# A change to a kernel

A Trainium2 kernel in Tile for eight cores. Each change is traced through the code before it is run; then its result is given, and at the end why.

## The inputs

From the reference program:

~~~python
kernel_name = 'mk_vit_tower_d1_tok_img256_94b556'
~~~

The reference program's inputs, by name, type and shape, before any split over the cores:

~~~text
x: bfloat16 [8, 3, 512, 512]
L0_tok_Wp: bfloat16 [768, 256]
L0_tok_bp: bfloat16 [256]
L0_tok_W1: bfloat16 [2, 256]
L0_tok_b1: bfloat16 [256]
L0_tok_W2: bfloat16 [256, 256]
L0_tok_b2: bfloat16 [256]
L0_attn_ln_gamma: bfloat16 [256]
L0_attn_ln_beta: bfloat16 [256]
L0_attn_W_qkv: bfloat16 [768, 256]
L0_attn_W_gate: bfloat16 [256, 256]
L0_attn_b_gate: bfloat16 [256]
L0_attn_W_final: bfloat16 [256, 256]
L0_attn_b_final: bfloat16 [256]
L0_ffn_W1: bfloat16 [256, 1024]
L0_ffn_b1: bfloat16 [1024]
L0_ffn_Wg: bfloat16 [1024, 8]
L0_ffn_bg: bfloat16 [8]
L0_ffn_Wd: bfloat16 [8, 1024, 256]
L0_ffn_bd: bfloat16 [8, 256]
~~~

## The kernel

This version passes the check below.

~~~python
import concourse.bass as bass
import concourse.tile as tile
from concourse import mybir
from concourse.masks import make_identity
from concourse.kernels.custom_comms.mesh import tile_mesh_allgather_device
AF = mybir.ActivationFunctionType
ALU = mybir.AluOpType
AX = mybir.AxisListType
ET = mybir.EngineType
BF = mybir.dt.bfloat16
F32 = mybir.dt.float32
F16 = mybir.dt.float16
I32 = mybir.dt.int32
U16 = mybir.dt.uint16
PSUM = bass.MemoryType.PSUM
EPS = 1e-5
L_LO, L_HI = 1e-20, 1e30
def HTs16(t):
    return t[:].bitcast(F16).rearrange("p a (t r) -> p a t r", r=2)
def input_shard_spec():
    return {"x": (("core_a", "core_b", "hbm"), None, None, None)}
def kernel(tc, ins, outs):
    nc = tc.nc
    out = outs[0]
    const = tc.alloc_tile_pool(name="const", bufs=1)
    V, S, G, PE = nc.vector, nc.scalar, nc.gpsimd, nc.tensor
    S.preload_act_table_set("natural_log_exp_and_others")
    xpool = tc.alloc_tile_pool(name="xpool", bufs=1)
    wps = xpool.tile([96, 8, 256], BF, name="wps")
    wsrc = ins["L0_tok_Wp"].rearrange("(c py m s) d -> s (c py) m d", c=3, py=16, m=8, s=2)
    xs = xpool.tile([96, 32, 512], BF, name="xs")
    xin = ins["x"]
    def load_x(ch):
        for s in range(2):
            for c in range(3):
                p0 = s * 48 + c * 16
                src = xin[0, c].rearrange("(i py) w -> py i w", py=16)[:, ch * 8:(ch + 1) * 8, s:512]
                (nc.sync if s == 0 else nc.scalar).dma_start(out=xs[p0:p0 + 16, ch * 8:(ch + 1) * 8, 0:512 - s], in_=src)
    for s in range(2):
        nc.sync.dma_start(out=wps[s * 48:(s + 1) * 48], in_=wsrc[s])
    load_x(0)
    wqkv = xpool.tile([128, 8, 256], BF, name="wqkv")
    nc.scalar.dma_start(out=wqkv[:, 0:6, :], in_=ins["L0_attn_W_qkv"].rearrange("(a p) c -> p a c", p=128))
    nc.scalar.dma_start(out=wqkv[:, 6:8, :], in_=ins["L0_attn_W_gate"].rearrange("(a p) c -> p a c", p=128))
    load_x(1)
    load_x(2)
    load_x(3)
    vrows = const.tile([32, 128], BF, name="vrows")
    G.memset(vrows[:], 0.0)
    r = 0
    cols = {}
    for nm, src, n in [("w1", ins["L0_tok_W1"], 4), ("b1", ins["L0_tok_b1"], 2),
                       ("gam", ins["L0_attn_ln_gamma"], 2), ("bet", ins["L0_attn_ln_beta"], 2),
                       ("bg", ins["L0_attn_b_gate"], 2), ("fb1", ins["L0_ffn_b1"], 8)]:
        G.dma_start(out=vrows[r:r + n, :], in_=(src.rearrange("k (c p) -> (k c) p", p=128) if len(src.shape) > 1 else src.rearrange("(c p) -> c p", p=128)))
        cols[nm] = r
        r += n
    rows = const.tile([2, 256], BF, name="rows")
    bfin = const.tile([1, 256], BF, name="bfin")
    w2 = xpool.tile([128, 2, 256], BF, name="w2")
    G.dma_start(out=w2[:], in_=ins["L0_tok_W2"].rearrange("(a p) c -> p a c", p=128))
    G.dma_start(out=rows[0:1, :], in_=ins["L0_tok_bp"].rearrange("(o d) -> o d", o=1))
    G.dma_start(out=rows[1:2, :], in_=ins["L0_tok_b2"].rearrange("(o d) -> o d", o=1))
    wfn = xpool.tile([128, 2, 256], BF, name="wfn")
    G.dma_start(out=wfn[:], in_=ins["L0_attn_W_final"].rearrange("(a p) c -> p a c", p=128))
    G.dma_start(out=bfin[:], in_=ins["L0_attn_b_final"].rearrange("(o d) -> o d", o=1))
    ffw1 = const.tile([128, 2, 1024], BF, name="ffw1")
    nc.sync.dma_start(out=ffw1[:], in_=ins["L0_ffn_W1"].rearrange("(a p) c -> p a c", p=128))
    ffwg = const.tile([128, 8, 8], BF, name="ffwg")
    nc.sync.dma_start(out=ffwg[:], in_=ins["L0_ffn_Wg"].rearrange("(a p) c -> p a c", p=128))
    ffbg = const.tile([1, 8], BF, name="ffbg")
    nc.sync.dma_start(out=ffbg[:], in_=ins["L0_ffn_bg"].rearrange("(o d) -> o d", o=1))
    ffbd = const.tile([1, 8, 256], BF, name="ffbd")
    nc.sync.dma_start(out=ffbd[:], in_=ins["L0_ffn_bd"].rearrange("(o e) d -> o e d", o=1))
    ffwd = const.tile([128, 8, 8, 256], BF, name="ffwd")
    wdsrc = ins["L0_ffn_Wd"].rearrange("e (k p) d -> p e k d", p=128)
    for k in range(4):
        nc.sync.dma_start(out=ffwd[:, 2 * k:2 * k + 2], in_=wdsrc[:, 2 * k:2 * k + 2])
    ident = const.tile([128, 128], BF, name="ident")
    make_identity(nc, ident[:])
    id16 = const.tile([128, 128], F16, name="id16")
    V.tensor_copy(id16[:], ident[:])
    ones = const.tile([2, 128], BF, name="ones")
    V.memset(ones[:], 1.0)
    onec = const.tile([128, 1], F32, name="onec")
    V.memset(onec[:], 1.0)
    eps1 = const.tile([128, 2], F32, name="eps1")
    V.memset(eps1[:, 0:1], EPS)
    V.memset(eps1[:, 1:2], EPS * EPS)
    kw = dict(allow_small_or_imprecise_dtypes=True)
    w8 = const.tile([128, 8], F32, name="w8")
    G.iota(w8[:], pattern=[[-1, 8]], base=8, channel_multiplier=0, **kw)
    m128 = const.tile([128, 8], F32, name="m128")
    G.iota(m128[:], pattern=[[128, 8]], base=0, channel_multiplier=0, **kw)
    tokv = const.tile([128, 8], F32, name="tokv")
    G.iota(tokv[:], pattern=[[128, 8]], base=-1024, channel_multiplier=1, **kw)
    pcol = const.tile([128, 1], F32, name="pcol")
    G.iota(pcol[:], pattern=[[0, 1]], base=0, channel_multiplier=1, **kw)
    s15 = const.tile([1, 15], F32, name="s15")
    G.iota(s15[:], pattern=[[1, 15]], base=0, channel_multiplier=0, **kw)
    iq = const.tile([128, 128], F16, name="iq")
    G.iota(iq[:], pattern=[[0, 8], [1, 16]], base=0, channel_multiplier=0, **kw)
    i16 = const.tile([128, 120], F16, name="i16")
    G.iota(i16[:], pattern=[[1, 120]], base=0, channel_multiplier=0, **kw)
    su = const.tile([128, 128], F16, name="su")
    G.iota(su[:], pattern=[[1, 128]], base=0, channel_multiplier=0, **kw)
    V.tensor_scalar(out=su[:], in0=su[:], scalar1=pcol[:, 0:1], scalar2=None, op0=ALU.is_gt)
    on16 = const.tile([128, 128], F16, name="on16")
    V.memset(on16[:], 1.0)
    M1 = const.tile([128, 9, 8], F16, name="M1")
    V.memset(M1[:], 0.0)
    hh = const.tile([128, 8, 256], F32, name="hh")
    n1s = const.tile([128, 8, 256], F16, name="n1s")
    nrm = xpool.tile([128, 2, 1024], F16, name="nrm")
    n1T = xpool.tile([128, 2, 1024], F16, name="n1T")
    qT = const.tile([128, 2, 1024], F16, name="qT")
    kT = const.tile([128, 2, 1024], F16, name="kT")
    gT = const.tile([128, 2, 1024], F16, name="gT")
    vv = const.tile([128, 8, 256], F16, name="vv")
    aT = const.tile([128, 2, 1024], F16, name="aT")
    wT = xpool.tile([128, 2, 1024], BF, name="wT")
    wfT = const.tile([128, 2, 256], BF, name="wfT")
    pv = const.tile([128, 32], F32, name="pv")
    hid = xpool.tile([128, 2, 1024], F16, name="hid")
    with tc.tile_pool(name="psT", bufs=2, space=PSUM) as psT, \
         tc.tile_pool(name="psE", bufs=3, space=PSUM) as psE, \
         tc.tile_pool(name="psQ", bufs=3, space=PSUM) as psQ, \
         tc.tile_pool(name="wk", bufs=3) as wk, \
         tc.manual_schedule(engines={ET.Activation}):
        pt = psT.tile([128, 1024], BF, name="pt")
        PE.transpose(pt[:, 0:32], vrows[:, :], ident[0:32, 0:32])
        V.tensor_copy(pv[:], pt[:, 0:32])
        hbg = const.tile([128, 2], F32, name="hbg")
        V.tensor_scalar(out=hbg[:], in0=pv[:, cols["bg"]:cols["bg"] + 2], scalar1=0.5, scalar2=None, op0=ALU.mult)
        gidx = wk.tile([128, 32], F32, name="gidx")
        G.iota(gidx[:], pattern=[[1, 32]], base=0, channel_multiplier=0, allow_small_or_imprecise_dtypes=True)
        V.tensor_scalar(out=gidx[:], in0=gidx[:], scalar1=1.0 / 31.0, scalar2=None, op0=ALU.mult)
        for c in range(2):
            pa = wk.tile([128, 32], F32, name="pa")
            pb = wk.tile([128, 32], F32, name="pb")
            V.tensor_scalar(out=pa[:], in0=gidx[:], scalar1=pv[:, cols["w1"] + c:cols["w1"] + c + 1],
                            scalar2=pv[:, cols["b1"] + c:cols["b1"] + c + 1], op0=ALU.mult, op1=ALU.add)
            V.tensor_scalar(out=pb[:], in0=gidx[:], scalar1=pv[:, cols["w1"] + 2 + c:cols["w1"] + 3 + c],
                            scalar2=None, op0=ALU.mult)
            tmp = wk.tile([128, 32, 32], F32, name="postmp")
            V.tensor_tensor(out=tmp[:], in0=pa[:].unsqueeze(2).to_broadcast([128, 32, 32]),
                            in1=pb[:].unsqueeze(1).to_broadcast([128, 32, 32]), op=ALU.add)
            V.tensor_scalar(out=hid[:, c, :], in0=tmp[:].rearrange("p a b -> p (a b)"), scalar1=0.0, scalar2=None, op0=ALU.max)
        for c in range(2):
            pt = psT.tile([128, 1024], BF, name="pt")
            for a in range(8):
                PE.transpose(pt[:, a * 128:(a + 1) * 128], wqkv[:, a, c * 128:(c + 1) * 128], ident[:])
            S.copy(wT[:, c, :], pt[:])
        pt = psT.tile([128, 1024], BF, name="pt")
        for c in range(2):
            for a in range(2):
                PE.transpose(pt[:, c * 256 + a * 128:c * 256 + (a + 1) * 128], wfn[:, a, c * 128:(c + 1) * 128], ident[:])
        V.tensor_scalar(out=wfT[:].rearrange("p a b -> p (a b)"), in0=pt[:, 0:512], scalar1=0.5, scalar2=None, op0=ALU.mult)
        gates = []
        for half in range(2):
            ptn = psT.tile([128, 1024], F16, name="pt")
            pt1 = psT.tile([128, 1024], F16, name="pt")
            for pr in range(2):
                mv = wk.tile([128, 2, 2], F32, name="mv")
                for u in range(2):
                    t4 = pr * 2 + u
                    T = half * 4 + t4
                    pe = psE.tile([128, 256], F32, name="pe")
                    for c in range(2):
                        PE.matmul(pe[:], lhsT=hid[:, c, T * 128:(T + 1) * 128], rhs=w2[:, c, :], start=(c == 0), stop=False)
                    PE.matmul(pe[:], lhsT=ones[0:2, 0:128], rhs=rows[0:2, :], start=False, stop=False)
                    for m in range(8):
                        lhsT = xs[:, T * 4:(T + 1) * 4, :].rearrange("p i (j x) -> p (i j) x", x=16)[:, :, 2 * m]
                        PE.matmul(pe[:], lhsT=lhsT, rhs=wps[:, m, :], start=False, stop=(m == 7))
                    st = wk.tile([128, 6], F32, name="st")
                    V.bn_stats(st[:], pe[:])
                    V.bn_aggr(mv[:, u, :], st[:])
                    S.copy(hh[:, T, :], pe[:])
                ln = wk.tile([128, 2, 2], F32, name="ln")
                S.activation(out=ln[:, 0, :], in_=mv[:, :, 1], func=AF.Ln, scale=1.0, bias=eps1[:, 0:1])
                S.activation(out=ln[:, 1, :], in_=mv[:, :, 1], func=AF.Ln, scale=1.0 + EPS, bias=eps1[:, 1:2])
                rs = wk.tile([128, 2, 2], F32, name="rs")
                S.activation(out=rs[:], in_=ln[:], func=AF.Exp, scale=-0.5)
                for u in range(2):
                    t4 = pr * 2 + u
                    T = half * 4 + t4
                    n12 = wk.tile([128, 256], F16, name="n12")
                    V.tensor_scalar(out=n12[:], in0=hh[:, T, :], scalar1=mv[:, u, 0:1], scalar2=rs[:, 1, u:u + 1], op0=ALU.subtract, op1=ALU.mult)
                    V.tensor_scalar(out=n1s[:, T, :], in0=hh[:, T, :], scalar1=mv[:, u, 0:1], scalar2=rs[:, 0, u:u + 1], op0=ALU.subtract, op1=ALU.mult)
                    for c in range(2):
                        PE.transpose(ptn[:, c * 512 + t4 * 128:c * 512 + (t4 + 1) * 128], n12[:, c * 128:(c + 1) * 128], id16[:])
                        PE.transpose(pt1[:, c * 512 + t4 * 128:c * 512 + (t4 + 1) * 128], n1s[:, T, c * 128:(c + 1) * 128], id16[:])
            hs = slice(half * 512, half * 512 + 512)
            for c in range(2):
                V.tensor_scalar(out=nrm[:, c, hs], in0=ptn[:, c * 512:(c + 1) * 512],
                                scalar1=pv[:, cols["gam"] + c:cols["gam"] + c + 1],
                                scalar2=pv[:, cols["bet"] + c:cols["bet"] + c + 1], op0=ALU.mult, op1=ALU.add)
            for g in range(2):
                for kind, dst in (("q", qT), ("k", kT)):
                    base = (0 if kind == "q" else 256) + g * 128
                    pq = psQ.tile([128, 512], F32, name="pq")
                    for c in range(2):
                        PE.matmul(pq[:], lhsT=wT[:, c, base:base + 128], rhs=nrm[:, c, hs], start=(c == 0), stop=(c == 1))
                    if kind == "q":
                        S.mul(dst[:, g, hs], pq[:], 32 ** -0.5)
                    else:
                        V.tensor_copy(dst[:, g, hs], pq[:])
            for c in range(2):
                S.copy(n1T[:, c, hs], pt1[:, c * 512:(c + 1) * 512])
            for t4 in range(4):
                T = half * 4 + t4
                pq = psQ.tile([128, 512], F32, name="pq")
                for c in range(2):
                    PE.matmul(pq[:, 0:256], lhsT=nrm[:, c, T * 128:(T + 1) * 128], rhs=wT[:, c, 512:768], start=(c == 0), stop=(c == 1))
                V.tensor_copy(vv[:, T, :], pq[:, 0:256])
        for half in range(2):
            hs = slice(half * 512, half * 512 + 512)
            for g in range(2):
                pq = psQ.tile([128, 512], F32, name="pq")
                for c in range(2):
                    PE.matmul(pq[:], lhsT=wT[:, c, 768 + g * 128:768 + (g + 1) * 128], rhs=n1T[:, c, hs], start=(c == 0), stop=(c == 1))
                S.activation(out=gT[:, g, hs], in_=pq[:], func=AF.Tanh, scale=0.5, bias=hbg[:, g:g + 1])
    xpool.release()
    Lall = const.tile([128, 2, 8, 4], F32, name="Lall")
    with tc.tile_pool(name="psS", bufs=3, space=PSUM, reuse_waits="tile") as psS, \
         tc.tile_pool(name="psO", bufs=1, space=PSUM, reuse_waits="tile") as psO, \
         tc.tile_pool(name="ep", bufs=12) as ep, \
         tc.tile_pool(name="sm", bufs=4) as sm, \
         tc.manual_schedule(engines={ET.PE, ET.Activation}):
        Es, accs, vss = {}, {}, {}
        def pv_mm(g, it, j):
            if (g, it) not in vss:
                rL = sm.tile([128, 4], F32, name="rL")
                V.reciprocal(rL[:], Lall[:, g, it, :])
                vs = sm.tile([128, 4, 32], BF, name="vs")
                V.tensor_tensor(out=vs[:], in0=vv[:, it, g * 128:(g + 1) * 128].rearrange("p (h d) -> p h d", h=4),
                                in1=rL[:].unsqueeze(2).to_broadcast([128, 4, 32]), op=ALU.mult)
                vss[(g, it)] = vs
            for h in range(4):
                PE.matmul(accs[g][32 * h:32 * h + 32, j * 512:(j + 1) * 512], lhsT=vss[(g, it)][:, h, :],
                          rhs=Es[(g, it, h)][:, j * 512:(j + 1) * 512], start=(it == 0), stop=(it == 7))
        def finish(g):
            V.scalar_tensor_tensor(out=aT[:, g, :], in0=gT[:, g, :], scalar=1.0, in1=accs[g][:], op0=ALU.add, op1=ALU.mult)
        for n in range(64):
            g, it, h = n // 32, (n // 4) % 8, n % 4
            hp = slice(32 * h, 32 * h + 32)
            sp = psS.tile([128, 1024], F32, name="sp")
            for j in range(2):
                PE.matmul(sp[:, j * 512:(j + 1) * 512], lhsT=qT[hp, g, it * 128:(it + 1) * 128],
                          rhs=kT[hp, g, j * 512:(j + 1) * 512], start=True, stop=True)
            E = ep.tile([128, 1024], BF, name="E")
            S.activation(out=E[:], in_=sp[:], func=AF.Exp, accum_out=Lall[:, g, it, h:h + 1])
            Es[(g, it, h)] = E
            if h >= 2 and n >= 4:
                g0, i0 = (n // 4 - 1) // 8, (n // 4 - 1) % 8
                if i0 == 0 and h == 2:
                    accs[g0] = psO.tile([128, 1024], F32, name="acc")
                pv_mm(g0, i0, h - 2)
                if i0 == 7 and h == 3:
                    finish(g0)
        pv_mm(1, 7, 0)
        pv_mm(1, 7, 1)
        finish(1)
    flag = const.tile([1, 1], I32, name="flag")
    with tc.tile_pool(name="psF", bufs=1, space=PSUM, reuse_waits="tile") as psF, \
         tc.tile_pool(name="fk", bufs=1) as fk:
        Lf = Lall[:].rearrange("p a b c -> p (a b c)")
        cl = fk.tile([128, 64], F32, name="cl")
        V.tensor_scalar(out=cl[:], in0=Lf, scalar1=L_LO, scalar2=L_HI, op0=ALU.max, op1=ALU.min)
        V.tensor_tensor(out=cl[:], in0=cl[:], in1=Lf, op=ALU.not_equal)
        bad = fk.tile([128, 1], F32, name="bad")
        V.tensor_reduce(out=bad[:], in_=cl[:], axis=AX.X, op=ALU.max)
        pf = psF.tile([1, 1], F32, name="pf")
        PE.matmul(pf[:], lhsT=bad[:], rhs=onec[:], start=True, stop=True)
        V.tensor_copy(flag[:], pf[:])
    fv = nc.values_load(flag[0:1, 0:1], min_val=0, max_val=128)
    with tc.If(fv > 0):
        with tc.tile_pool(name="fps", bufs=1, space=PSUM) as fps, tc.tile_pool(name="fb", bufs=1) as fb:
            for g in range(2):
                zz = fb.tile([128, 512], BF, name="zz")
                V.memset(zz[:], 0.0)
                acc = fps.tile([128, 1024], F32, name="facc")
                for j in range(2):
                    PE.matmul(acc[:, j * 512:(j + 1) * 512], lhsT=zz[:, 0:128], rhs=zz[:], start=True, stop=True)
                oacc = fb.tile([128, 1024], F32, name="oacc")
                V.tensor_copy(oacc[:], acc[:])
                with tc.For_i(0, 8) as it:
                    qs = fb.tile([128, 128], F16, name="qs")
                    V.tensor_copy(qs[:], qT[:, g, bass.ds(it * 128, 128)])
                    vsl = fb.tile([128, 128], F16, name="vsl")
                    V.tensor_copy(vsl[:], vv[:, bass.ds(it, 1), g * 128:(g + 1) * 128].rearrange("p o c -> p (o c)"))
                    fL = fb.tile([128, 4], F32, name="fL")
                    fm = fb.tile([128, 4], F32, name="fm")
                    fvs = fb.tile([128, 4, 32], BF, name="fvs")
                    fo = fps.tile([128, 1024], F32, name="fo")
                    for h in range(4):
                        hp = slice(32 * h, 32 * h + 32)
                        sp = fps.tile([128, 1024], F32, name="fsp")
                        for j in range(2):
                            PE.matmul(sp[:, j * 512:(j + 1) * 512], lhsT=qs[hp, :],
                                      rhs=kT[hp, g, j * 512:(j + 1) * 512], start=True, stop=True)
                        V.tensor_reduce(out=fm[:, h:h + 1], in_=sp[:], axis=AX.X, op=ALU.max, negate=True)
                        E = fb.tile([128, 1024], BF, name="fE")
                        S.activation(out=E[:], in_=sp[:], func=AF.Exp, bias=fm[:, h:h + 1], scale=1.0, accum_out=fL[:, h:h + 1])
                        V.reciprocal(fL[:, h:h + 1], fL[:, h:h + 1])
                        V.tensor_scalar(out=fvs[:, h, :], in0=vsl[:, hp], scalar1=fL[:, h:h + 1], scalar2=None, op0=ALU.mult)
                        for j in range(2):
                            PE.matmul(fo[hp, j * 512:(j + 1) * 512], lhsT=fvs[:, h, :], rhs=E[:, j * 512:(j + 1) * 512],
                                      start=True, stop=True)
                    V.tensor_tensor(out=oacc[:], in0=oacc[:], in1=fo[:], op=ALU.add)
                V.scalar_tensor_tensor(out=aT[:, g, :], in0=gT[:, g, :], scalar=1.0, in1=oacc[:], op0=ALU.add, op1=ALU.mult)
    post = tc.alloc_tile_pool(name="post", bufs=1)
    H2 = post.tile([128, 8, 256], F32, name="H2")
    n2T = post.tile([128, 2, 1024], F16, name="n2T")
    HT = post.tile([128, 4, 1024], F32, name="HT")
    with tc.tile_pool(name="psA", bufs=2, space=PSUM, reuse_waits="tile") as psA, \
         tc.tile_pool(name="psB", bufs=2, space=PSUM, reuse_waits="tile") as psB, \
         tc.tile_pool(name="psC", bufs=2, space=PSUM, reuse_waits="tile") as psC, \
         tc.tile_pool(name="psL", bufs=1, space=PSUM, reuse_waits="tile") as psL, \
         tc.tile_pool(name="wk2", bufs=3) as wk:
        lg = psL.tile([128, 8, 8], F32, name="lg")
        with tc.manual_schedule(engines={ET.Activation}):
            for half in range(2):
                ptn = psB.tile([128, 1024], F16, name="ptn")
                mv = wk.tile([128, 4, 2], F32, name="mv2")
                for t4 in range(4):
                    T = half * 4 + t4
                    pa = psA.tile([128, 256], F32, name="pa")
                    PE.matmul(pa[:], lhsT=id16[:], rhs=n1s[:, T, :], start=True, stop=False)
                    PE.matmul(pa[:], lhsT=ones[0:1, 0:128], rhs=bfin[0:1, :], start=False, stop=False)
                    for g in range(2):
                        PE.matmul(pa[:], lhsT=aT[:, g, T * 128:(T + 1) * 128], rhs=wfT[:, g, :], start=False, stop=(g == 1))
                    V.tensor_tensor(out=H2[:, T, :], in0=pa[:], in1=hh[:, T, :], op=ALU.add)
                    st = wk.tile([128, 6], F32, name="st2")
                    V.bn_stats(st[:], H2[:, T, :])
                    V.bn_aggr(mv[:, t4, :], st[:])
                ln = wk.tile([128, 4], F32, name="ln2")
                S.activation(out=ln[:], in_=mv[:, :, 1], func=AF.Ln, scale=1.0, bias=eps1[:, 0:1])
                rs = wk.tile([128, 4], F32, name="rs2")
                S.activation(out=rs[:], in_=ln[:], func=AF.Exp, scale=-0.5)
                for t4 in range(4):
                    T = half * 4 + t4
                    n2 = wk.tile([128, 256], F16, name="n2")
                    V.tensor_scalar(out=n2[:], in0=H2[:, T, :], scalar1=mv[:, t4, 0:1], scalar2=rs[:, t4:t4 + 1], op0=ALU.subtract, op1=ALU.mult)
                    for c in range(2):
                        PE.transpose(ptn[:, c * 512 + t4 * 128:c * 512 + (t4 + 1) * 128], n2[:, c * 128:(c + 1) * 128], id16[:])
                hs = slice(half * 512, half * 512 + 512)
                V.tensor_copy(n2T[:, :, hs], ptn[:].rearrange("p (c t) -> p c t", c=2))
            for half in range(2):
                hs = slice(half * 512, half * 512 + 512)
                for k in range(8):
                    ph = psC.tile([128, 512], F32, name="ph")
                    for c in range(2):
                        PE.matmul(ph[:], lhsT=ffw1[:, c, k * 128:(k + 1) * 128], rhs=n2T[:, c, hs], start=(c == 0), stop=(c == 1))
                    S.activation(out=HTs16(HT)[:, k // 2, hs, k % 2], in_=ph[:], func=AF.Gelu, bias=pv[:, cols["fb1"] + k:cols["fb1"] + k + 1], scale=1.0)
                for t4 in range(4):
                    T = half * 4 + t4
                    for k in range(8):
                        PE.matmul(lg[:, T, :], lhsT=HTs16(HT)[:, k // 2, T * 128:(T + 1) * 128, k % 2], rhs=ffwg[:, k, :], start=(k == 0), stop=False)
                    PE.matmul(lg[:, T, :], lhsT=ones[0:1, 0:128], rhs=ffbg[0:1, :], start=False, stop=True)
        ob = post.tile([128, 8, 256], BF, name="ob")
        mx = wk.tile([128, 8], F32, name="mx")
        V.tensor_reduce(out=mx[:], in_=lg[:], axis=AX.X, op=ALU.max)
        dl = wk.tile([128, 8, 8], F32, name="dl")
        V.tensor_tensor(out=dl[:], in0=lg[:], in1=mx[:].unsqueeze(2).to_broadcast([128, 8, 8]), op=ALU.subtract)
        cc = wk.tile([128, 8, 8], F32, name="cc")
        V.scalar_tensor_tensor(out=cc[:], in0=dl[:], scalar=0.0, in1=w8[:].unsqueeze(1).to_broadcast([128, 8, 8]),
                               op0=ALU.is_equal, op1=ALU.mult)
        cm = wk.tile([128, 8], F32, name="cm")
        V.tensor_reduce(out=cm[:], in_=cc[:], axis=AX.X, op=ALU.max)
        V.tensor_tensor(out=M1[:, 0:8, :], in0=cc[:], in1=cm[:].unsqueeze(2).to_broadcast([128, 8, 8]), op=ALU.is_equal)
        ex = wk.tile([128, 8, 8], F32, name="ex")
        S.activation(out=ex[:], in_=dl[:], func=AF.Exp)
        rx = psL.tile([128, 192], F32, name="rx")
        rk = rx[:, 0:72].rearrange("p (t e) -> p t e", e=8)
        PE.matmul(rk, lhsT=su[:], rhs=M1[:], start=True, stop=False)
        for T in range(8):
            PE.matmul(rk[:, T + 1:9, :], lhsT=on16[:], rhs=M1[:, T:T + 1, :].to_broadcast([128, 8 - T, 8]),
                      start=False, stop=(T == 7))
        cnt = wk.tile([128, 8], F32, name="cnt")
        V.tensor_copy(cnt[:], rk[:, 8, :])
        gt = wk.tile([128, 8, 8], F32, name="gt")
        V.tensor_tensor(out=gt[:], in0=cnt[:].unsqueeze(2).to_broadcast([128, 8, 8]),
                        in1=m128[:].unsqueeze(1).to_broadcast([128, 8, 8]), op=ALU.is_gt)
        tl = wk.tile([128, 8], F32, name="tl")
        V.tensor_reduce(out=tl[:], in_=gt[:], axis=AX.X, op=ALU.add)
        en = wk.tile([128, 8], F32, name="en")
        V.tensor_tensor_scan(out=en[:], data0=tl[:], data1=tl[:], initial=0.0, op0=ALU.add, op1=ALU.bypass)
        sb = wk.tile([128, 8], F32, name="sb")
        V.tensor_tensor(out=sb[:], in0=en[:], in1=tl[:], op=ALU.subtract)
        V.tensor_scalar(out=sb[:], in0=sb[:], scalar1=128.0, scalar2=None, op0=ALU.mult)
        t1 = wk.tile([128, 8, 8], F32, name="t1")
        V.tensor_tensor(out=t1[:], in0=rk[:, 0:8, :], in1=sb[:].unsqueeze(1).to_broadcast([128, 8, 8]), op=ALU.add)
        V.tensor_tensor(out=t1[:], in0=t1[:], in1=M1[:, 0:8, :], op=ALU.mult)
        slot = wk.tile([128, 8], F32, name="slot")
        V.tensor_reduce(out=slot[:], in_=t1[:], axis=AX.X, op=ALU.add)
        hi = wk.tile([128, 8], F32, name="hi")
        V.tensor_scalar(out=hi[:], in0=slot[:], scalar1=-7.5, scalar2=0.0625, op0=ALU.add, op1=ALU.mult)
        V.tensor_scalar(out=hi[:], in0=hi[:], scalar1=12582912.0, scalar2=12582912.0, op0=ALU.add, op1=ALU.subtract)
        low = wk.tile([128, 8], F32, name="low")
        V.scalar_tensor_tensor(out=low[:], in0=hi[:], scalar=-16.0, in1=slot[:], op0=ALU.mult, op1=ALU.add)
        LOW = post.tile([128, 8, 128], F16, name="LOW")
        SCV = post.tile([128, 8, 120], F16, name="SCV")
        ix = rx[:, 72:192]
        for T in range(8):
            V.tensor_scalar(out=LOW[:, T, :], in0=iq[:], scalar1=low[:, T:T + 1], scalar2=None, op0=ALU.is_equal)
            V.tensor_scalar(out=SCV[:, T, :], in0=i16[:], scalar1=hi[:, T:T + 1], scalar2=tokv[:, T:T + 1],
                            op0=ALU.is_equal, op1=ALU.mult)
            PE.matmul(ix, lhsT=LOW[:, T, :], rhs=SCV[:, T, :], start=(T == 0), stop=(T == 7))
        idx = post.tile([128, 120], U16, name="idx")
        for hf in range(2):
            V.tensor_scalar(out=idx[:, hf * 60:(hf + 1) * 60], in0=ix[:, hf * 60:(hf + 1) * 60], scalar1=1024.0, scalar2=1023.0,
                            op0=ALU.add, op1=ALU.min)
        ce = wk.tile([1, 15, 8], F32, name="ce")
        V.tensor_tensor(out=ce[:], in0=en[0:1, :].unsqueeze(1).to_broadcast([1, 15, 8]),
                        in1=s15[:].unsqueeze(2).to_broadcast([1, 15, 8]), op=ALU.is_le)
        ef = wk.tile([1, 15], F32, name="ef")
        V.tensor_reduce(out=ef[:], in_=ce[:], axis=AX.X, op=ALU.add)
        ei = post.tile([1, 15], I32, name="ei")
        V.tensor_scalar(out=ei[:], in0=ef[:], scalar1=7.0, scalar2=None, op0=ALU.min)
        sloti = post.tile([128, 8], I32, name="sloti")
        V.tensor_copy(sloti[:], slot[:])
        sm_ = wk.tile([128, 8], F32, name="sm_")
        V.tensor_reduce(out=sm_[:], in_=ex[:], axis=AX.X, op=ALU.add)
        pr = post.tile([128, 8], F32, name="pr")
        V.reciprocal(pr[:], sm_[:])
    HTs = post.tile([128, 4, 1920], F32, name="HTs")
    yd = tc.dram_tile([1920, 256], BF, name="yd")
    yg = post.tile([128, 8, 256], BF, name="yg")
    with tc.tile_pool(name="psY", bufs=8, space=PSUM, reuse_waits="tile") as psY, \
         tc.tile_pool(name="wk3", bufs=4) as wk:
        _, evs = nc.values_load_multi_w_load_instructions(ei[0:1, :], engines=[ET.PE], min_val=0, max_val=7)
        for hf in range(2):
            tiles = list(range(7)) if hf == 0 else list(range(7, 15))
            pys = {}
            for kp in range(4):
                G.indirect_copy(HTs[:, kp, hf * 960:(hf + 1) * 960], HT[:, kp, :], idx[:, hf * 60:(hf + 1) * 60], True)
                for st in tiles:
                    if kp == 0:
                        pys[st] = psY.tile([128, 256], F32, name="py")
                        PE.matmul(pys[st][:], lhsT=ones[0:1, 0:128], rhs=ffbd[0:1, bass.ds(evs[st], 1), :].rearrange("p o c -> p (o c)"),
                                  start=True, stop=False)
                    for par in range(2):
                        PE.matmul(pys[st][:], lhsT=HTs16(HTs)[:, kp, st * 128:(st + 1) * 128, par],
                                  rhs=ffwd[:, bass.ds(evs[st], 1), 2 * kp + par, :].rearrange("p o c -> p (o c)"),
                                  start=False, stop=(kp == 3 and par == 1))
            for st in tiles:
                ys = wk.tile([128, 256], BF, name="ys")
                S.copy(ys[:], pys[st][:])
                nc.sync.dma_start(out=yd[st * 128:(st + 1) * 128, :], in_=ys[:])
        for T in range(8):
            G.indirect_dma_start(out=yg[:, T, :], out_offset=None, in_=yd[:, :],
                                 in_offset=bass.IndirectOffsetOnAxis(ap=sloti[:, T:T + 1], axis=0))
            V.scalar_tensor_tensor(out=ob[:, T, :], in0=yg[:, T, :], scalar=pr[:, T:T + 1], in1=H2[:, T, :], op0=ALU.mult, op1=ALU.add)
    every = post.tile([128, 8, 2048], BF, name="every")
    tile_mesh_allgather_device(tc, every[:], ob[:].rearrange("p a b -> p (a b)"), "R p f -> S p R f",
                               replica_groups=[list(range(8))])
    for r in range(8):
        nc.sync.dma_start(out=out[r].rearrange("(t p) d -> p t d", p=128),
                          in_=every[:, r, :].rearrange("p (t d) -> p t d", t=8))
    post.release()
    const.release()
~~~

## The check

Each version is built for the chip and then run in the instruction-level simulator with its race detector on. The run must end, and the outputs must be finite and agree with the reference within bounds. A version can fail by a data race, a semaphore race, a deadlock, NaN or inf, wrong values, a read of memory that it has not written, or a refusal by the build. The simulator fills memory that was never written with NaN and refuses most reads of bytes that still belong to an earlier tile. Tile gives a tile its slot at its first write; tiles of one tag take their slots in the order in which the code first writes them, while other ready work may be reordered; a deadlock over slots is found when the kernel is built.

## Change 1, to the kernel above

~~~diff
--- before.py
+++ after.py
@@ -2,7 +2,8 @@
 import concourse.tile as tile
 from concourse import mybir
 from concourse.masks import make_identity
-from concourse.kernels.custom_comms.mesh import tile_mesh_allgather_device
+from concourse.kernels.custom_comms.operand import get_peer_info
+from concourse.libnrt import PhysicalAddress, logical_to_physical_core_id
 AF = mybir.ActivationFunctionType
 ALU = mybir.AluOpType
 AX = mybir.AxisListType
@@ -15,6 +16,9 @@
 PSUM = bass.MemoryType.PSUM
 EPS = 1e-5
 L_LO, L_HI = 1e-20, 1e30
+def phys(arm, r):
+    base = arm.logical - arm.logical % 8
+    return PhysicalAddress.from_phys(logical_to_physical_core_id(base + r, arm.node_id_4), node_id=arm.node_id_4)
 def HTs16(t):
     return t[:].bitcast(F16).rearrange("p a (t r) -> p a t r", r=2)
 def input_shard_spec():
@@ -448,15 +452,30 @@
                 ys = wk.tile([128, 256], BF, name="ys")
                 S.copy(ys[:], pys[st][:])
                 nc.sync.dma_start(out=yd[st * 128:(st + 1) * 128, :], in_=ys[:])
-        for T in range(8):
-            G.indirect_dma_start(out=yg[:, T, :], out_offset=None, in_=yd[:, :],
-                                 in_offset=bass.IndirectOffsetOnAxis(ap=sloti[:, T:T + 1], axis=0))
-            V.scalar_tensor_tensor(out=ob[:, T, :], in0=yg[:, T, :], scalar=pr[:, T:T + 1], in1=H2[:, T, :], op0=ALU.mult, op1=ALU.add)
-    every = post.tile([128, 8, 2048], BF, name="every")
-    tile_mesh_allgather_device(tc, every[:], ob[:].rearrange("p a b -> p (a b)"), "R p f -> S p R f",
-                               replica_groups=[list(range(8))])
-    for r in range(8):
-        nc.sync.dma_start(out=out[r].rearrange("(t p) d -> p t d", p=128),
-                          in_=every[:, r, :].rearrange("p (t d) -> p t d", t=8))
+    every = post.tile([128, 4, 7, 2, 256], BF, name="every")
+    outv = out[:, :, :].rearrange("r (t p) d -> p t r d", p=128)
+    with tc.collective(replica_groups=[list(range(8))], shared_outs=[every[:]], sems=4) as cc:
+        for q in range(4):
+            for T in (2 * q, 2 * q + 1):
+                G.indirect_dma_start(out=yg[:, T, :], out_offset=None, in_=yd[:, :],
+                                     in_offset=bass.IndirectOffsetOnAxis(ap=sloti[:, T:T + 1], axis=0))
+                V.scalar_tensor_tensor(out=ob[:, T, :], in0=yg[:, T, :], scalar=pr[:, T:T + 1], in1=H2[:, T, :],
+                                       op0=ALU.mult, op1=ALU.add)
+            for arm in tc.SwitchCoreId([ET.Pool, ET.SP], n=256):
+                rank = arm.logical % 8
+                pa0 = phys(arm, 0)
+                if rank != 0:
+                    peer = get_peer_info(arm.pa, pa0)
+                    cc.remote_dma(every[:, q, rank - 1], ob[:, 2 * q:2 * q + 2, :], remote_sem=cc.sems[q],
+                                  pid=peer.peer_pid, routing_id=peer.peer_routing_id, dma_engine_mask=peer.peer_dma_mask)
+                else:
+                    if q == 0:
+                        cc.wait_entry_barrier(synchronizes=[every[:]])
+                    inc = sum(get_peer_info(phys(arm, r), pa0).peer_dma_mask.bit_count() for r in range(1, 8))
+                    cc.wait_inc(cc.sems[q], inc, acquire=[every[:, q]])
+                    for T in (2 * q, 2 * q + 1):
+                        nc.sync.dma_start(out=outv[:, T, 0, :], in_=ob[:, T, :])
+                    for T in (2 * q, 2 * q + 1):
+                        nc.sync.dma_start(out=outv[:, T, 1:8, :], in_=every[:, q, :, T % 2, :])
     post.release()
     const.release()
~~~

### Trace

1. Hunks in order.
 - Imports: `tile_mesh_allgather_device` goes; `get_peer_info`, `PhysicalAddress` and `logical_to_physical_core_id` arrive.
 - `phys(arm, r)`: a build-time address of rank r in the arm's group of eight cores.
 - The tail: the gather loop leaves the `psY`/`wk3` block and is cut into four quarters q. `every` becomes `[128, 4, 7, 2, 256]`. A `tc.collective` with four semaphores encloses the quarters. Ranks 1 to 7 send `ob` quarters to rank 0, and rank 0 alone stores to `out`. The old per-core store of eight slices is gone.

2. Space. The old `every` was 8*2048*2 = 32768 bytes per partition. The new one is 4*7*2*256*2 = 28672 bytes. The pool `post` shrinks by 4096 bytes, and no new PSUM tile appears. Space closes.

3. The move out of the `psY`/`wk3` block. The moved lines use `yg`, `yd`, `sloti`, `pr`, `ob` and `H2`. All are `post` tiles or the DRAM tile, and `post.release()` is still last. Nothing from `wk` or `psY` is read. Could the indirect read of `yd` run before the 15 stores `nc.sync.dma_start(out=yd[st * 128:...` land? The read names `in_=yd[:, :]`, the whole tile, so it overlaps all 15 stores, and the tracked dependency is on their semaphores. The two halves write st 0..6 and 7..14, which is 1920 rows. Closed.

4. Quarter loop on the producing side.
 - q=0 gives T 0, 1. q=1 gives T 2, 3. q=3 gives T 6, 7. All eight T are covered once.
 - For each T, GpSimd issues the gather into `yg[:, T, :]` and VectorE writes `ob[:, T, :]` from it, as before. The operands are SBUF and the scalar `pr[:, T:T + 1]` is a `[128, 1]` fp32 column, so the engine rules hold.
 - `ob[:, 2 * q:2 * q + 2, :]` is then read by the remote DMA or by rank 0's local stores. It covers exactly the two slices just written. Later quarters write other slices, so no later write overtakes a read of an earlier quarter.

5. Shapes of the transfer. The destination `every[:, q, rank - 1]` is `[128, 2, 256]` bf16, and the source is `[128, 2, 256]` bf16. Rank 1 lands in index 0, rank 4 in 3, rank 7 in 6, so the seven slots fill and no index leaves 0..6. Partitions come from dim 0 on both sides, which the Trainium skill (SBUF) requires. There is no cast, so no engine restriction on casting applies. Distinct ranks and distinct q write disjoint bytes, so two remote writes never meet.

6. Shapes of the store. `outv` is "r (t p) d -> p t r d", shape [128, 8, 8, 256]. `outv[:, T, 0, :]` is [128, 256], matching `ob[:, T, :]`. `outv[:, T, 1:8, :]` is [128, 7, 256], matching `every[:, q, :, T % 2, :]`.
 - T=5 means q=2 and T%2=1. The sender's second slice in quarter 2 is `ob` slice 5, so the mapping is right.
 - Output index r reads slot r-1, which rank r wrote. The old code placed rank r's shard at `out[r]`, so the ordering agrees.
 - Over the run, 8 stores of r=0 and 8 stores of r=1..7 cover every element of `out` on rank 0 once.

7. Semaphore counts. Rank r sends with `dma_engine_mask=peer.peer_dma_mask`, where `peer = get_peer_info(arm.pa, pa0)`. Rank 0 waits for the sum over r=1..7 of the bit count of `get_peer_info(phys(arm, r), pa0).peer_dma_mask`. Does the second form name the same pair? In the arm with `arm.logical % 8 == r`, `phys(arm, r)` is built from base + r, which is that arm's logical id, on the same `node_id_4`. So it should be the address `arm.pa` gives. The Trainium skill (DMA) says each participating engine's last descriptor is a strongly ordered +1 that lands after that engine's data. A bit count per sender is therefore the matching unit, and only the full sum releases the wait. How `remote_dma` counts internally is not printed.

8. Can increments of different quarters meet one wait? Quarter q uses `cc.sems[q]`, and `sems=4` gives indices 0..3. Each semaphore receives one transfer from each of seven senders and is waited on once. The hazard of two DMAs in flight on one semaphore is met only in the form where the wait demands the sum of all of them, so no partial fill passes. Closed.

9. Could a remote write reach rank 0 while `every`'s bytes still belong to an earlier tile? `shared_outs=[every[:]]` names the buffer to the collective, and rank 0 does `cc.wait_entry_barrier(synchronizes=[every[:]])` at q=0, before its first `wait_inc`. The printed sender arm has no explicit barrier call. Whether `remote_dma` waits for the peers' ready signals by itself is inside the helper and left out. The declaration of the shared output and the barrier's argument indicate that the collective orders entry; no printed line shows a sender skipping it.

10. Deadlock. Senders wait for nothing from rank 0 beyond entry. Rank 0 waits for senders, in order q=0, 1, 2, 3. If rank 0's queue stalls at q=0, only its own quarter 1 is delayed; the senders' quarters do not depend on it. The wait chain is acyclic. The arms are chosen on Pool and SP, and the gather on Pool precedes the switch in each quarter on every rank. Closed.

11. Reads of `every` on ranks 1 to 7. Their own copy is never written, but the only local reads, the stores from `every[:, q, :, T % 2, :]`, stand in the `else` arm, taken when rank is 0. On rank 0, `acquire=[every[:, q]]` ties the four quarter reads to their waits. No unwritten read is made there.

12. Unwritten output. The arms of ranks 1 to 7 issue no store to `out`; in the passing code every core stored all eight slices. If the comparison reads each core's own `out`, seven of them stay unwritten and the fill would show. If one copy, rank 0's, is the result, all is written by step 6. The printed check says only that "the outputs" must agree; which core's copy it reads is not printed. The input is sharded by `input_shard_spec`, while no output shard spec is printed, so the result is not assembled from per-core shards, and one complete copy suffices for a single read-back. This stays the main risk.

13. Tail. A sender's `ob` must stay intact until its last transfer is read. `post.release()` follows the collective, and no tile is allocated afterwards, so nothing overwrites `ob`. Closed.

14. Weighing. Indices, counts, dependencies and space all agree. The riskiest new access is the remote write into `every[:, q, rank - 1]`; the per-quarter `wait_inc` with `acquire` orders rank 0's later accesses behind it. Three points rest on unprinted lines: how `remote_dma` counts, entry ordering on the sender, and the outputs of ranks 1 to 7. No printed line produces a failure, so the forecast is a pass, held with moderate confidence.

Verdict before the run: it passes the check (chance of passing: 64 in 100).

### Result

The version passed the check.

## Why change 1 passed

A near version was refused by the build:

~~~text
AssertionError: expected contiguous dims after the partition dim: ap=[[14336, 128], [1792, 2], [1, 256]]
~~~

From that version to this one:

~~~diff
--- before.py
+++ after.py
@@ -453,5 +453,5 @@
                 S.copy(ys[:], pys[st][:])
                 nc.sync.dma_start(out=yd[st * 128:(st + 1) * 128, :], in_=ys[:])
-    every = post.tile([128, 8, 7, 256], BF, name="every")
+    every = post.tile([128, 4, 7, 2, 256], BF, name="every")
     outv = out[:, :, :].rearrange("r (t p) d -> p t r d", p=128)
     with tc.collective(replica_groups=[list(range(8))], shared_outs=[every[:]], sems=4) as cc:
@@ -467,13 +467,15 @@
                 if rank != 0:
                     peer = get_peer_info(arm.pa, pa0)
-                    cc.remote_dma(every[:, 2 * q:2 * q + 2, rank - 1, :], ob[:, 2 * q:2 * q + 2, :], remote_sem=cc.sems[q],
+                    cc.remote_dma(every[:, q, rank - 1], ob[:, 2 * q:2 * q + 2, :], remote_sem=cc.sems[q],
                                   pid=peer.peer_pid, routing_id=peer.peer_routing_id, dma_engine_mask=peer.peer_dma_mask)
                 else:
+                    if q == 0:
+                        cc.wait_entry_barrier(synchronizes=[every[:]])
                     inc = sum(get_peer_info(phys(arm, r), pa0).peer_dma_mask.bit_count() for r in range(1, 8))
-                    cc.wait_inc(cc.sems[q], inc, acquire=[every[:, 2 * q:2 * q + 2]])
+                    cc.wait_inc(cc.sems[q], inc, acquire=[every[:, q]])
                     for T in (2 * q, 2 * q + 1):
                         nc.sync.dma_start(out=outv[:, T, 0, :], in_=ob[:, T, :])
                     for T in (2 * q, 2 * q + 1):
-                        nc.sync.dma_start(out=outv[:, T, 1:8, :], in_=every[:, T, :, :])
+                        nc.sync.dma_start(out=outv[:, T, 1:8, :], in_=every[:, q, :, T % 2, :])
     post.release()
     const.release()
~~~

The easiest place to break is the destination of `cc.remote_dma`. In the passing version `every` is `[128, 4, 7, 2, 256]`, so a partition row is 4*7*2*256 = 14336 elements, and `every[:, q, rank - 1]` leaves dims 2 and 256 with steps 256 and 1: one run of 512. The source `ob[:, 2 * q:2 * q + 2, :]` is likewise one run of 512.

The near version had `[128, 8, 7, 256]`, with the same 14336 row. Its `every[:, 2 * q:2 * q + 2, rank - 1, :]` jumps 7*256 = 1792 between its two slices. That is exactly the message's `[[14336, 128], [1792, 2], [1, 256]]`. The deciding rule, "expected contiguous dims after the partition dim", comes from the message. The message names no line, but this operand alone has that pattern.

Moving the pair next to 256 fixes the layout, and the local read follows it with `every[:, q, :, T % 2, :]`.

The near version also lacked `cc.wait_entry_barrier(synchronizes=[every[:]])`. The build stopped on the pattern, so what that absence alone would do is not run.

Rank 0's reads of `every` are ordered by `acquire=[every[:, q]]`, which makes that quarter's stores out of `every` wait for the announced count on `cc.sems[q]`.

On a chip. No chip run of this version is shown, and a pass in the simulator leaves that open.

The trace in hindsight. The forecast was right. Steps 5, 6 and 8 carry it: shapes, slot order and one semaphore per quarter recount correctly. Step 5 checked the destination's shape but never its steps, which is what the near version failed on.

Step 10 is loose in "Rank 0 waits for senders, in order q=0, 1, 2, 3": `cc.wait_inc` by default executes nothing and holds no engine; the later accesses to `every[:, q]` wait. Its next sentence, "only its own quarter 1 is delayed", is false: rank 0 issues all its stores to `out` with `nc.sync`, so a store that waits in quarter 0 also holds back those of quarters 2 and 3.

Steps 7, 9 and 12 rested on left-out lines: how `remote_dma` counts, how senders are held at entry, and which core's `out` is read. The pass settles for this check that rank 0's complete copy suffices, and that the counts and the entry order satisfy the simulator.

To carry over. When a gather is replaced by `cc.remote_dma` into slices of a shared tile, work out each operand's steps after the partition dim, not only its shape, and lay the tile out so that each sender's piece is one run.
